# Redistribution of the low-part splits of the normalised activations between GpSimd and VectorE in the attention phase, and a new gate for the transposed-input load

A Trainium2 kernel in raw Bass, reviewed for correctness before it was run.

## The reference

~~~python
import numpy as np
import jax
import jax.numpy as jnp
def _softmax(x, axis=-1):
    return jax.nn.softmax(x, axis=axis)
def _gelu(x):
    return jax.nn.gelu(x, approximate=True)
def _silu(x):
    return jax.nn.silu(x)
def _sigmoid(x):
    return jax.nn.sigmoid(x)
def _layernorm(x, axis=-1, eps=1e-05):
    m = jnp.mean(x, axis=axis, keepdims=True)
    v = jnp.var(x, axis=axis, keepdims=True)
    return (x - m) / jnp.sqrt(v + eps)
def _scatter_add(tgt, idx, src, axis=0):
    return tgt.at[idx].add(src)
def _segment_sum(src, seg, n):
    return jax.ops.segment_sum(src, seg, n)
kernel_name = 'mk_cond_seq_d1_seqx_r2_5cddd0'
def setup_inputs(seed: int=0):
    np.random.seed(seed)
    _w = jnp.asarray
    def _rec_inputs():
        import jax
        import jax.numpy as jnp
        _rk = jax.random.key(seed)
        x = 7.22e-05 + 1 * jax.random.normal(jax.random.fold_in(_rk, 1), (64, 128, 512), jnp.float32)
        _lenS = 128 - jax.random.randint(jax.random.fold_in(_rk, 7), (64,), 0, max(1, 128 // 4) + 1, jnp.int32)
        _lenS2 = 128 - jax.random.randint(jax.random.fold_in(_rk, 8), (64,), 0, max(1, 128 // 4) + 1, jnp.int32)
        cond_1024 = 0.0061147 + 1.02565 * jax.random.normal(jax.random.fold_in(_rk, 11), (64, 512), jnp.float32)
        return (x, cond_1024)
    x, cond_1024 = _rec_inputs()
    def _L0_cond_setup():
        import jax, jax.numpy as jnp
        import numpy as np
        DIM = 512
        MLP_RATIO = 4
        EPS = 1e-06
        def rmsnorm(x, w):
            return x * jax.lax.rsqrt(jnp.mean(x * x, axis=-1, keepdims=True) + EPS) * w
        def film(x, cond, w, b):
            ss = cond @ w + b
            scale, shift = jnp.split(ss, 2, axis=-1)
            return x * (1.0 + scale[:, None, :]) + shift[:, None, :]
        key = jax.random.key(seed)
        ks = jax.random.split(key, 16)
        B, N, D = (4, 1024, DIM)
        H = D * MLP_RATIO
        s = lambda fan_in: 1.0 / np.sqrt(fan_in)
        return {'x': jax.random.normal(ks[0], (B, N, D), jnp.float32), 'cond': jax.random.normal(ks[1], (B, D), jnp.float32), 'norm1_w': jnp.ones((D,), jnp.float32), 'film1_w': jax.random.normal(ks[2], (D, 2 * D), jnp.float32) * s(D), 'film1_b': jnp.zeros((2 * D,), jnp.float32), 'q_w': jax.random.normal(ks[3], (D, D), jnp.float32) * s(D), 'q_b': jnp.zeros((D,), jnp.float32), 'k_w': jax.random.normal(ks[4], (D, D), jnp.float32) * s(D), 'k_b': jnp.zeros((D,), jnp.float32), 'v_w': jax.random.normal(ks[5], (D, D), jnp.float32) * s(D), 'v_b': jnp.zeros((D,), jnp.float32), 'proj_w': jax.random.normal(ks[6], (D, D), jnp.float32) * s(D), 'proj_b': jnp.zeros((D,), jnp.float32), 'norm2_w': jnp.ones((D,), jnp.float32), 'film2_w': jax.random.normal(ks[7], (D, 2 * D), jnp.float32) * s(D), 'film2_b': jnp.zeros((2 * D,), jnp.float32), 'mlp_w1': jax.random.normal(ks[8], (D, H), jnp.float32) * s(D), 'mlp_b1': jnp.zeros((H,), jnp.float32), 'mlp_w2': jax.random.normal(ks[9], (H, D), jnp.float32) * s(H), 'mlp_b2': jnp.zeros((D,), jnp.float32)}
    _L0_cond_all = _L0_cond_setup()
    _L0_cond_in = {k: v for k, v in _L0_cond_all.items() if k in ('norm1_w', 'film1_w', 'film1_b', 'q_w', 'q_b', 'k_w', 'k_b', 'v_w', 'v_b', 'proj_w', 'proj_b', 'norm2_w', 'film2_w', 'film2_b', 'mlp_w1', 'mlp_b1', 'mlp_w2', 'mlp_b2')}
    del _L0_cond_all
    return {'x': x, 'cond_1024': cond_1024, 'L0_cond_norm1_w': _L0_cond_in['norm1_w'], 'L0_cond_film1_w': _L0_cond_in['film1_w'], 'L0_cond_film1_b': _L0_cond_in['film1_b'], 'L0_cond_q_w': _L0_cond_in['q_w'], 'L0_cond_q_b': _L0_cond_in['q_b'], 'L0_cond_k_w': _L0_cond_in['k_w'], 'L0_cond_k_b': _L0_cond_in['k_b'], 'L0_cond_v_w': _L0_cond_in['v_w'], 'L0_cond_v_b': _L0_cond_in['v_b'], 'L0_cond_proj_w': _L0_cond_in['proj_w'], 'L0_cond_proj_b': _L0_cond_in['proj_b'], 'L0_cond_norm2_w': _L0_cond_in['norm2_w'], 'L0_cond_film2_w': _L0_cond_in['film2_w'], 'L0_cond_film2_b': _L0_cond_in['film2_b'], 'L0_cond_mlp_w1': _L0_cond_in['mlp_w1'], 'L0_cond_mlp_b1': _L0_cond_in['mlp_b1'], 'L0_cond_mlp_w2': _L0_cond_in['mlp_w2'], 'L0_cond_mlp_b2': _L0_cond_in['mlp_b2']}
def reference(x, cond_1024, L0_cond_norm1_w, L0_cond_film1_w, L0_cond_film1_b, L0_cond_q_w, L0_cond_q_b, L0_cond_k_w, L0_cond_k_b, L0_cond_v_w, L0_cond_v_b, L0_cond_proj_w, L0_cond_proj_b, L0_cond_norm2_w, L0_cond_film2_w, L0_cond_film2_b, L0_cond_mlp_w1, L0_cond_mlp_b1, L0_cond_mlp_w2, L0_cond_mlp_b2):
    import jax
    import jax.numpy as jnp
    def _L0_cond_ref(x, cond, norm1_w, film1_w, film1_b, q_w, q_b, k_w, k_b, v_w, v_b, proj_w, proj_b, norm2_w, film2_w, film2_b, mlp_w1, mlp_b1, mlp_w2, mlp_b2):
        import jax, jax.numpy as jnp
        import numpy as np
        DIM = 512
        MLP_RATIO = 4
        EPS = 1e-06
        def rmsnorm(x, w):
            return x * jax.lax.rsqrt(jnp.mean(x * x, axis=-1, keepdims=True) + EPS) * w
        def film(x, cond, w, b):
            ss = cond @ w + b
            scale, shift = jnp.split(ss, 2, axis=-1)
            return x * (1.0 + scale[:, None, :]) + shift[:, None, :]
        B, N, D = x.shape
        x_in = x
        h = film(rmsnorm(x, norm1_w), cond, film1_w, film1_b)
        Q = h @ q_w + q_b
        K = h @ k_w + k_b
        V = h @ v_w + v_b
        scores = jnp.einsum('bnd,bmd->bnm', Q, K) * D ** (-0.5)
        attn = jax.nn.softmax(scores, axis=-1)
        out = jnp.einsum('bnm,bmd->bnd', attn, V)
        x = x_in + (out @ proj_w + proj_b)
        x_in = x
        h = film(rmsnorm(x, norm2_w), cond, film2_w, film2_b)
        h = jax.nn.gelu(h @ mlp_w1 + mlp_b1, approximate=False) @ mlp_w2 + mlp_b2
        return x_in + h
    x = _L0_cond_ref(x, cond_1024, L0_cond_norm1_w, L0_cond_film1_w, L0_cond_film1_b, L0_cond_q_w, L0_cond_q_b, L0_cond_k_w, L0_cond_k_b, L0_cond_v_w, L0_cond_v_b, L0_cond_proj_w, L0_cond_proj_b, L0_cond_norm2_w, L0_cond_film2_w, L0_cond_film2_b, L0_cond_mlp_w1, L0_cond_mlp_b1, L0_cond_mlp_w2, L0_cond_mlp_b2)
    return x
_drawn_inputs = setup_inputs
def setup_inputs(seed=0):
    import zlib
    import numpy as np
    out = dict(_drawn_inputs(seed))
    spreads = {'L0_cond_norm1_w': (1.0, 0.2),
     'L0_cond_film1_b': (0.0, 0.1),
     'L0_cond_q_b': (0.0, 0.1),
     'L0_cond_k_b': (0.0, 0.1),
     'L0_cond_v_b': (0.0, 0.1),
     'L0_cond_proj_b': (0.0, 0.1),
     'L0_cond_norm2_w': (1.0, 0.2),
     'L0_cond_film2_b': (0.0, 0.1),
     'L0_cond_mlp_b1': (0.0, 0.1),
     'L0_cond_mlp_b2': (0.0, 0.1)}
    factors = {}
    for name, (base, spread) in spreads.items():
        noise = np.random.default_rng([zlib.crc32(name.encode()), seed]).standard_normal(out[name].shape)
        drawn = base * np.exp(spread * noise) if base else spread * noise
        out[name] = jnp.asarray(drawn.astype(out[name].dtype))
    for name, factor in factors.items():
        out[name] = (out[name] * factor).astype(out[name].dtype)
    return out
~~~

## The kernel before

This version passed the check below.

Parts that the change does not touch are left out, as marked.

~~~python
from contextlib import ExitStack
import concourse.bass as bass
from concourse import mybir
F32 = mybir.dt.float32
F32R = mybir.dt.float32r
BF16 = mybir.dt.bfloat16
ACT = mybir.ActivationFunctionType
ALU = mybir.AluOpType
AX_X = mybir.AxisListType.X
P = 128
EPS = 1e-6
GB = 4
TOK = GB * P
STAGE = 2
def column_map(KD, KH):
    at, out = 0, {}
    for name, n in (("n1", KD), ("f1b", 2 * KD), ("bq", KD), ("bk", KD), ("bv", KD),
                    ("n2", KD), ("f2b", 2 * KD), ("b1", KH)):
        out[name] = (at, at + n)
        at += n
    return out
def split3(hi_a, lo_a, hi_b, lo_b):
    return ((hi_a, hi_b), (hi_a, lo_b), (lo_a, hi_b))
def wait_used(engine, sem, uses):
    if not isinstance(uses, int) or uses > 0:
        engine.wait_ge(sem, uses)
def group_pairs(engine, pairs, body):
# ... lines 28 to 34 left out
def cond_block_kernel(nc, x, xT, cols, rows, condT, wqT, wkT, wvT, wp, f1w, f2w, w1, w2, out, x2):
    B, N, D = x.shape
    H = w1.shape[1]
    KD, KH = D // P, H // P
    GROUPS = B // GB
    PAIRS = GROUPS // 2
    SCALE = float(D) ** -0.5
    assert N == P and KD == GB and D == TOK and KH % 4 == 0
    cmap = column_map(KD, KH)
    with ExitStack() as ctx:
        def tensor(stack, name, shape, dt=F32):
            return stack.enter_context(nc.sbuf_tensor(name, shape, dt))
        def sem(name):
            return ctx.enter_context(nc.semaphore(name))
        def sems(name, n):
            return [sem(f"{name}{i}") for i in range(n)]
        def keep(name, shape, dt=F32):
            return tensor(ctx, name, shape, dt)
        vecs = keep("vecs", [P, cols.shape[1]])
        ident = keep("ident", [P, P])
# ... lines 55 to 74 left out
        with ExitStack() as attn:
            def own(name, shape, dt=F32):
                return tensor(attn, name, shape, dt)
            qk_hi, qk_lo, vp_hi, vp_lo = (own(n, [P, KD, D], F32R) for n in ("qk_hi", "qk_lo", "vp_hi", "vp_lo"))
            film1 = own("film1", [P, 2 * KD, B])
# ... lines 80 to 83 left out
            h = own("h", [P, KD, TOK])
            key_bias = own("key_bias", [P, TOK])
            v_hi, v_lo = own("v_hi", [P, GB, D], F32R), own("v_lo", [P, GB, D], F32R)
            probs = own("probs", [P, GB, P])
            top, exp_bias, den, rden = (own(n, [P, GB]) for n in ("top", "exp_bias", "den", "rden"))
            pT_hi, pT_lo = own("pT_hi", [P, TOK], F32R), own("pT_lo", [P, TOK], F32R)
            with ExitStack() as early:
                condT_sb = tensor(early, "condT", [P, KD, B])
                bv_wide = tensor(early, "bv_wide", [P, KD, P])
                bp_wide = tensor(early, "bp_wide", [P, D])
                one_plus = tensor(early, "one_plus", [P, 2, KD])
            g = own("g", [P, KD, TOK])
        w2_hi, w2_lo = keep("w2_hi", [P, KH, D], F32R), keep("w2_lo", [P, KH, D], F32R)
        act_full = [keep(f"act_full{r}", [P, TOK]) for r in range(2)]
        act_hi = [keep(f"act_hi{r}", [P, TOK], F32R) for r in range(2)]
        act_lo = [keep(f"act_lo{r}", [P, TOK], F32R) for r in range(2)]
        def bank(name, shape):
            return ctx.enter_context(nc.psum_tensor(name, shape, F32))
        ring = [bank(f"ring{r}", [P, D]) for r in range(4)]
        turn = [bank(f"turn{r}", [P, KD, P]) for r in range(2)]
        score = bank("score", [P, GB, P])
        pT = bank("pT", [P, TOK])
        vec = score[:].rearrange("p b t -> p (b t)")
        film_ps = pT[:].rearrange("p (j b) -> p j b", j=2 * KD)
        hidden = [vec, pT[:]]
        loads = ("vecs", "condT", "f1w", "f2w", "bp", "b2")
        loaded = {n: sem("loaded_" + n) for n in loads}
        qk_loaded = sems("qk_loaded", KD)
        ident_zero, ident_done, const_done, bv_wide_done = (
            sem(n) for n in ("ident_zero", "ident_done", "const_done", "bv_wide_done"))
        prod_full, prod_hi, prod_lo = (sems(n, KD) for n in ("prod_full", "prod_hi", "prod_lo"))
        vec_full, vec_read, row_full, row_read = (sem(n) for n in ("vec_full", "vec_read", "row_full", "row_read"))
        film_full, film_read, one_plus_done, bq_bk_done = (
            sem(n) for n in ("film_full", "film_read", "one_plus_done", "bq_bk_done"))
        wv_loaded = sems("wv_loaded", KD)
        weights_hi, weights_lo = sem("weights_hi"), sem("weights_lo")
        ones_r_done = sem("ones_r_done")
        xT_loaded, rstd_hi_done, rstd_lo_done, diag_done, spread, x_scaled, h_done = (
            sem(n) for n in ("xT_loaded", "rstd_hi_done", "rstd_lo_done", "diag_done", "spread", "x_scaled", "h_done"))
        h_last_done = sem("h_last_done")
        x_loaded, stored = ([sems(f"{n}{p}_", GB) for p in range(2)] for n in ("x_loaded", "stored"))
        summed, eps_added, rstd_done, normed, biased = (
            sem(n) for n in ("summed", "eps_added", "rstd_done", "normed", "biased"))
        turn_full, turn_read = sems("turn_full", 2), sems("turn_read", 2)
        coef_ready, h_hi_done, h_lo_done = sem("coef_ready"), sem("h_hi_done"), sem("h_lo_done")
        ring_full, ring_read = sems("ring_full", 4), sems("ring_read", 4)
        key_bias_done, v_hi_done, scored, top_done, bias_done, exp_done = (
            sem(n) for n in ("key_bias_done", "v_hi_done", "scored", "top_done", "bias_done", "exp_done"))
        pT_full, pT_hi_done, pT_read, rden_done = (sem(n) for n in ("pT_full", "pT_hi_done", "pT_read", "rden_done"))
        piece_loaded, piece_hi, pieces_split = sems("piece_loaded", STAGE), sem("piece_hi"), sem("pieces_split")
        hidden_full, hidden_read = sems("hidden_full", 2), sems("hidden_read", 2)
        act_hi_done, act_lo_done, act_used = sems("act_hi_done", 2), sems("act_lo_done", 2), sems("act_used", 2)
        total_full, total_read = sems("total_full", GB), sems("total_read", GB)
        xT_chunks = xT.rearrange("(k p) n -> p k n", p=P)
        x_groups, x2_groups, out_groups = (a.rearrange("(g b) t d -> g t b d", b=GB) for a in (x, x2, out))
        def col(name):
            a, b = cmap[name]
            return vecs[:, a:b]
        def tokens(b):
            return slice(b * P, (b + 1) * P)
        wqT_hi, wqT_lo, wkT_hi, wkT_lo = wvT_hi, wvT_lo, wp_hi, wp_lo = h_hi[1], h_lo[1], v_hi, v_lo
        diag_hi, diag_lo = pT_hi, pT_lo
        h_ring = [h_mlp[b % 2][:] for b in range(GB)]
        def before_mlp(n):
            return isinstance(n, int) and n == GROUPS - 1
        def piece(w_1, w_2, t):
            if t < KH:
                return w_1[:, :, t * P:(t + 1) * P]
            return w_2[:, t - KH, :].rearrange("p (a n) -> p a n", a=KD)
        def stage_of(t):
            return stage[t % STAGE][:].rearrange("p (a n) -> p a n", a=KD)
        W1_AT = {n: range(c * KH // 4, (c + 1) * KH // 4) for c, n in enumerate((0, 1, GROUPS - 2, GROUPS - 1))}
        def w1_pieces(n):
            return W1_AT.get(n, ()) if isinstance(n, int) else ()
        TURN_AT = [5 + 2 * b for b in range(GB)]
        SUM_AT = 3
        block = ctx.enter_context(nc.Block())
        @block.sync
        def _(sp):
            def chunked(a):
                return a.rearrange("(k p) n -> p k n", p=P)
            def load(m, use_source, p, b):
                sp.dma_start(x_in[p][:, b, :], use_source[m][:, b, :]).then_inc(x_loaded[p][b], 16)
            def load_xT(n):
                sp.dma_start(xT_in[:], xT_chunks[:, :, bass.ds(TOK * n, TOK)]).then_inc(xT_loaded, 16)
            def load_piece(t):
                if t >= STAGE:
                    sp.wait_ge(pieces_split, t - STAGE + 1)
                if t < KH:
                    src = w1[:, t * P:(t + 1) * P].rearrange("(k p) n -> p k n", p=P)
                else:
                    src = w2[(t - KH) * P:(t - KH + 1) * P, :].rearrange("p (a n) -> p a n", a=KD)
                sp.dma_start(stage_of(t), src).then_inc(piece_loaded[t % STAGE], 16)
            for k in range(KD):
                sp.dma_start(wqT_sb[:, k, :], wqT[tokens(k), :]).then_inc(qk_loaded[k], 16)
                sp.dma_start(wkT_sb[:, k, :], wkT[tokens(k), :]).then_inc(qk_loaded[k], 16)
            sp.dma_start(vecs[:], cols).then_inc(loaded["vecs"], 16)
            sp.dma_start(condT_sb[:], chunked(condT)).then_inc(loaded["condT"], 16)
            sp.dma_start(f1w_sb[:], chunked(f1w)).then_inc(loaded["f1w"], 16)
            for b in range(GB):
                load(0, x_groups, 0, b)
            for k in range(KD):
                sp.dma_start(wvT_sb[:, k, :], wvT[tokens(k), :]).then_inc(wv_loaded[k], 16)
                sp.dma_start(wp_sb[:, k, :], wp[tokens(k), :]).then_inc(wv_loaded[k], 16)
            load_xT(0)
            sp.dma_start(bp_wide[:], rows[0:1, :].broadcast_to([P, D])).then_inc(loaded["bp"], 16)
            sp.dma_start(b2_wide[:], rows[1:2, :].broadcast_to([P, D])).then_inc(loaded["b2"], 16)
            sp.dma_start(f2w_sb[:], chunked(f2w)).then_inc(loaded["f2w"], 16)
            for b in range(GB):
                load(1, x_groups, 1, b)
            def attention(n, p, i):
                if not before_mlp(n):
                    sp.wait_ge(h_done, (KD - 1) * n + KD - 1)
                    sp.wait_ge(h_last_done, n + 1)
                    load_xT(n + 1)
                for t in w1_pieces(n):
                    load_piece(t)
                if isinstance(i, int) and n == GROUPS - 1:
                    for t in range(KH, KH + STAGE):
                        load_piece(t)
                for b in range(GB):
                    sp.wait_ge(ring_read[b], 3 * n + 3)
                    sp.dma_start(x2_groups[n][:, b, :], x_in[p][:, b, :]).then_inc(stored[p][b], 16)
                if isinstance(i, int) and n == GROUPS - 1:
                    for t in range(KH + STAGE, KH + 2 * STAGE):
                        load_piece(t)
                for b in range(GB):
                    sp.wait_ge(stored[p][b], 16 * i + 16)
                    if isinstance(i, int) and i == PAIRS - 1:
                        load(p, x2_groups, p, b)
                    else:
                        load(n + 2, x_groups, p, b)
            def mlp(n, p, i):
                if isinstance(n, int) and n == 0:
                    for t in range(KH + 2 * STAGE, 2 * KH):
                        load_piece(t)
                for b in range(GB):
                    sp.wait_ge(total_read[b], n + 1)
                    sp.dma_start(out_groups[n][:, b, :], x_in[p][:, b, :]).then_inc(stored[p][b], 16)
                if isinstance(i, int) and i == PAIRS - 1 and p == 0:
                    return
                for b in range(GB):
                    sp.wait_ge(stored[p][b], 16 * (PAIRS + i) + 16)
                    if not (isinstance(i, int) and i == PAIRS - 1):
                        load(n + 2, x2_groups, p, b)
                if isinstance(i, int) and i == PAIRS - 1:
                    for b in range(GB):
                        sp.wait_ge(stored[0][b], 16 * 2 * PAIRS)
            group_pairs(sp, PAIRS, attention)
            group_pairs(sp, PAIRS, mlp)
        @block.gpsimd
        def _(pool):
            nc.gpsimd.memset(ident[:], 0.0).then_inc(ident_zero, 1)
            pool.wait_ge(ident_zero, 1)
            nc.gpsimd.affine_select(out=ident[:], in_=ident[:], compare_op=ALU.not_equal, fill=1.0,
                                    base=0, pattern=[[-1, P]], channel_multiplier=1).then_inc(ident_done, 1)
            nc.gpsimd.memset(ones[:], 1.0).then_inc(const_done, 1)
            nc.gpsimd.memset(minus_half[:], -0.5).then_inc(const_done, 1)
            nc.gpsimd.memset(eps_sum[:], EPS * D).then_inc(const_done, 1)
            pool.wait_ge(const_done, 3)
            nc.gpsimd.tensor_copy(ones_r[:], ones[:]).then_inc(ones_r_done, 1)
            pool.wait_ge(ident_done, 1)
            def norm(m):
                pool.wait_ge(summed, GB * m + GB)
                nc.gpsimd.tensor_tensor(rstd[:], sumsq[:], eps_sum[:].broadcast_to([P, GB]),
                                        ALU.add).then_inc(eps_added, 1)
                pool.wait_ge(eps_added, m + 1)
                nc.gpsimd.tensor_tensor(rstd[:], rstd[:], minus_half[:].broadcast_to([P, GB]),
                                        ALU.pow).then_inc(rstd_done, 1)
            def diagonals(m):
                pool.wait_ge(rstd_done, m + 1)
                nc.gpsimd.tensor_tensor(rstd_hi[:], rstd[:], ones[:, 0:GB], ALU.mult).then_inc(rstd_hi_done, 1)
                pool.wait_ge(rstd_hi_done, m + 1)
                nc.gpsimd.tensor_tensor(rstd_lo[:], rstd[:], rstd_hi[:].bitcast(F32),
                                        ALU.subtract).then_inc(rstd_lo_done, 1)
                for part, diag in ((rstd_hi, diag_hi), (rstd_lo, diag_lo)):
                    if part is rstd_lo:
                        pool.wait_ge(rstd_lo_done, m + 1)
                    nc.gpsimd.tensor_tensor(
                        diag[:].rearrange("p (b t) -> p b t", b=GB), ident[:].unsqueeze(1).broadcast_to([P, GB, P]),
                        part[:].bitcast(F32).unsqueeze(2).broadcast_to([P, GB, P]), ALU.mult).then_inc(diag_done, 1)
            def add_bias(p, row):
                for b in range(GB):
                    last = nc.gpsimd.tensor_tensor(x_in[p][:, b, :], x_in[p][:, b, :], row[:], ALU.add)
                last.then_inc(biased, 1)
            def split_piece(t):
                pool.wait_ge(piece_loaded[t % STAGE], 16 * (t // STAGE) + 16)
                nc.gpsimd.tensor_copy(piece(w1_hi, w2_hi, t), stage_of(t)).then_inc(piece_hi, 1)
                pool.wait_ge(piece_hi, t + 1)
                nc.gpsimd.tensor_tensor(piece(w1_lo, w2_lo, t), stage_of(t), piece(w1_hi, w2_hi, t).bitcast(F32),
                                        ALU.subtract).then_inc(pieces_split, 1)
            def h_low(m, p, k):
                pool.wait_ge(h_hi_done, KD * m + k + 1)
                nc.gpsimd.tensor_tensor(h_lo[p][:, k, :], h[:, k, :], h_hi[p][:, k, :].bitcast(F32),
                                        ALU.subtract).then_inc(h_lo_done, 1)
            def attention(n, p, i):
                norm(n + 1)
                if not before_mlp(n):
                    diagonals(n + 1)
                for t in w1_pieces(n):
                    split_piece(t)
                if before_mlp(n):
                    pool.wait_ge(normed, GB)
                add_bias(1 - p, b2_wide if before_mlp(n) else attn_bias)
                if not before_mlp(n):
                    for k in range(2):
                        h_low(n + 1, 1 - p, k)
            def mlp(n, p, i):
                late = []
                if isinstance(n, int) and n == 0:
                    for b in range(GB):
                        pool.wait_ge(ring_read[b], 3 * GROUPS)
                    for t in range(KH, KH + KH // 2):
                        split_piece(t)
                    late = range(KH + KH // 2, 2 * KH)
                if not (isinstance(n, int) and n == GROUPS - 1):
                    norm(GROUPS + n + 1)
                    for t in late:
                        split_piece(t)
                    pool.wait_ge(normed, GB * (n + 1) + GB)
                    add_bias(1 - p, b2_wide)
            norm(0)
            diagonals(0)
            pool.wait_ge(row_read, 1)
            pool.wait_ge(loaded["b2"], 16)
            add_bias(0, attn_bias)
            pool.wait_ge(film_full, 2)
            group_pairs(pool, PAIRS, attention)
            group_pairs(pool, PAIRS, mlp)
        @block.tensor
        def _(pe):
            def product(bank_ap, steps, full):
                for t, (a, b) in enumerate(steps):
                    mm = pe.matmul(bank_ap, a, b, start=t == 0, stop=t == len(steps) - 1)
                if full is not None:
                    mm.then_inc(full, 1)
            def spread_rstd(m):
                pe.wait_ge(diag_done, 2 * m + 2)
                wait_used(pe, x_scaled, KD * m)
                rows_ps = turn[0][:].rearrange("p k t -> p (k t)")
                pe.matmul(rows_ps, ones_r[:], diag_hi[:], start=True, stop=False)
                pe.matmul(rows_ps, ones_r[:], diag_lo[:], start=False, stop=True).then_inc(spread, 1)
            def transpose_x(n, b):
                r = b % 2
                pe.wait_ge(normed, GB * n + b + 1)
                wait_used(pe, turn_read[r], 2 * n + b // 2)
                for k in range(KD):
                    mm = pe.transpose(turn[r][:, k, :], x_norm[r][:, k * P:(k + 1) * P], ident[:])
                mm.then_inc(turn_full[r], 1)
            def film_product(w, name):
                pe.wait_ge(loaded[name], 16)
                for j in range(2 * KD):
                    product(film_ps[:, j, :], [(w[:, k, tokens(j)], condT_sb[:, k, :]) for k in range(KD)],
                            film_full if j == 2 * KD - 1 else None)
            def setup():
                def weight_product(w, a_hi, a_lo, b_hi, b_lo):
                    for k in range(KD):
                        pe.wait_ge(weights_hi, 2 * (KD * w + k) + 2)
                        pe.wait_ge(weights_lo, 2 * (KD * w + k) + 2)
                        for c in range(KD):
                            if w == 1 and k == 0:
                                pe.wait_ge(prod_lo[c], 1)
                            for t, (a, b) in enumerate(split3(a_hi[:, k, tokens(c)], a_lo[:, k, tokens(c)],
                                                              b_hi[:, k, :], b_lo[:, k, :])):
                                mm = pe.matmul(ring[c][:], a, b, start=k == 0 and t == 0, stop=k == KD - 1 and t == 2)
                            if k == KD - 1:
                                mm.then_inc(prod_full[c], 1)
                weight_product(0, wqT_hi, wqT_lo, wkT_hi, wkT_lo)
                pe.wait_ge(loaded["condT"], 16)
                film_product(f1w_sb, "f1w")
                pe.wait_ge(loaded["vecs"], 16)
                for v, (w, b) in enumerate(((wkT_sb, "bq"), (wqT_sb, "bk"))):
                    for c in range(KD):
                        product(vec[:, v * KD + c:v * KD + c + 1],
                                [(w[:, k, tokens(c)], col(b)[:, k:k + 1]) for k in range(KD)],
                                vec_full if (v, c) == (1, KD - 1) else None)
                pe.wait_ge(ones_r_done, 1)
                spread_rstd(0)
# ... lines 362 to 369 left out
            def g_product(n, p):
                pe.wait_ge(h_hi_done, GB * n + GB)
                for j in range(KD):
                    wait_used(pe, ring_read[j], 3 * n)
# ... lines 374 to 385 left out
            def scores(n):
# ... lines 387 to 393 left out
                for b in range(GB):
                    product(score[:, b, :],
                            [(g[:, k, tokens(b)], h[:, k, tokens(b)]) for k in range(KD)]
                            + [(key_bias[:, tokens(b)], ones[:])], scored if b == GB - 1 else None)
            def transpose_probs(n):
                pe.wait_ge(exp_done, GB * n + GB)
# ... lines 400 to 410 left out
            def attention(n, p, i):
                g_product(n, p)
                v_product(n, p, 0)
                scores(n)
                if not before_mlp(n):
                    spread_rstd(n + 1)
                v_product(n, p, 1)
# ... lines 418 to 429 left out
            def up(n, p, j):
                if j == 0:
                    pe.wait_ge(h_hi_done, GB * (GROUPS + n) + GB)
                    pe.wait_ge(h_lo_done, GB * (GROUPS + n) + GB)
                    if isinstance(n, int) and n == 0:
# ... lines 435 to 441 left out
            def down(n, j):
# ... lines 443 to 446 left out
                if isinstance(n, int) and n == GROUPS - 1 and j == KH - 1:
                    pe.wait_ge(act_lo_done[r], use + 1)
                    for b in range(GB):
# ... lines 450 to 452 left out
                        mm.then_inc(total_full[b], 1)
                    return
                for b in range(GB):
                    if j == 0:
# ... lines 457 to 467 left out
            def mlp(n, p, i):
                last = isinstance(n, int) and n == GROUPS - 1
                up(n, p, 0)
                for j in range(KH):
                    if j + 1 < KH:
                        up(n, p, j + 1)
                    down(n, j)
                    if not last and j in TURN_AT:
                        transpose_x(n + 1, TURN_AT.index(j))
            setup()
# ... lines 478 to 480 left out
        def _(act):
# ... lines 482 to 488 left out
            def modulate_last(m):
# ... lines 490 to 492 left out
                for b in range(GB):
                    last = nc.scalar.activation(h[:, k, tokens(b)], xT_in[:, k, tokens(b)], ACT.Identity,
                                                bias=coef[:, KD + k, b:b + 1], scale=coef[:, k, b:b + 1])
                last.then_inc(h_last_done, 1)
            def h_high(m, p, k):
                if k < KD - 1:
                    act.wait_ge(h_done, (KD - 1) * m + k + 1)
                else:
                    act.wait_ge(h_last_done, m + 1)
                nc.scalar.copy(h_hi[p][:, k, :], h[:, k, :]).then_inc(h_hi_done, 1)
            def h_high_mlp(n, p, b):
                act.wait_ge(turn_read[b % 2], 2 * n + b // 2 + 1)
                nc.scalar.copy(h_hi[p][:, :, tokens(b)], h_ring[b]).then_inc(h_hi_done, 1)
            def modulate(n, b):
                act.wait_ge(turn_full[1], 2 * n + b // 2 + 1)
# ... lines 508 to 519 left out
            def attention(n, p, i):
# ... lines 521 to 533 left out
                if before_mlp(n):
# ... lines 535 to 538 left out
                    modulate(0, 3)
                else:
                    modulate_last(n + 1)
                    h_high(n + 1, 1 - p, 0)
# ... lines 543 to 546 left out
                if before_mlp(n):
                    h_high_mlp(0, 1 - p, 2)
                    v_high(n, 3)
                    h_high_mlp(0, 1 - p, 3)
                else:
                    h_high(n + 1, 1 - p, 2)
                    v_high(n, 3)
                    h_high(n + 1, 1 - p, 3)
            def gelu(n, j):
# ... lines 556 to 559 left out
                elif j == 1:
                    wait_used(act, total_full[GB - 1], n)
                else:
                    act.wait_ge(act_used[1], (KH // 2 - 1) * n + j // 2)
                b1 = col("b1")[:, j:j + 1]
                nc.scalar.activation(act_hi[r][:], hidden[r], ACT.Gelu, bias=b1).then_inc(act_hi_done[r], 1)
                nc.scalar.activation(act_full[r][:], hidden[r], ACT.Gelu, bias=b1).then_inc(hidden_read[r], 1)
            def mlp(n, p, i):
# ... lines 568 to 571 left out
                for j in range(KH):
                    gelu(n, j)
                    if not last and j == SUM_AT:
                        for b in range(GB):
                            sum_squares(GROUPS + n + 1, 1 - p, PAIRS + i + p, b)
                    if not last and j - 1 in TURN_AT:
                        b = TURN_AT.index(j - 1)
                        if b % 2:
                            modulate(n + 1, b)
                    if not last and j - 2 in TURN_AT:
                        b = TURN_AT.index(j - 2)
                        h_high_mlp(n + 1, 1 - p, b)
# ... lines 584 to 606 left out
        def _(dve):
# ... lines 608 to 614 left out
            def modulate_attn(m, k):
                dve.wait_ge(x_scaled, KD * m + k + 1)
                for b in range(GB):
                    last = dve.tensor_scalar(h[:, k, tokens(b)], xT_in[:, k, tokens(b)], coef[:, k, b:b + 1],
                                             coef[:, KD + k, b:b + 1], ALU.mult, ALU.add)
                last.then_inc(h_done, 1)
            def h_low_attn(m, p, k):
                dve.wait_ge(h_hi_done, KD * m + k + 1)
                dve.tensor_tensor(h_lo[p][:, k, :], h[:, k, :], h_hi[p][:, k, :].bitcast(F32),
                                  ALU.subtract).then_inc(h_lo_done, 1)
# ... lines 625 to 639 left out
            def h_low(n, p, b):
                dve.wait_ge(h_hi_done, GB * (GROUPS + n) + b + 1)
                dve.tensor_tensor(h_lo[p][:, :, tokens(b)], h_ring[b], h_hi[p][:, :, tokens(b)].bitcast(F32),
                                  ALU.subtract).then_inc(h_lo_done, 1)
# ... lines 644 to 659 left out
            def setup():
# ... lines 661 to 685 left out
                for k in range(KD):
                    h_low_attn(0, 0, k)
                for c in range(KD):
                    low_part(1, vp_hi, vp_lo, c)
                dve.wait_ge(vec_read, 2)
                dve.wait_ge(bq_bk_done, 1)
                key_terms(0)
                dve.wait_ge(row_full, 1)
                dve.wait_ge(loaded["bp"], 16)
                dve.tensor_tensor(attn_bias[:], vec, bp_wide[:], ALU.add).then_inc(row_read, 1)
                film_coefs(1, film2, "f2b", "n2")
            def key_terms(m):
                dve.wait_ge(h_done, (KD - 1) * m + KD - 1)
                dve.wait_ge(h_last_done, m + 1)
                dve.tensor_scalar(key_bias[:], h[:, 0, :], wq_bk[:, 0:1], bq_bk[:], ALU.mult,
                                  ALU.add).then_inc(key_bias_done, 1)
                for k in range(1, KD):
                    dve.wait_ge(key_bias_done, KD * m + k)
                    dve.scalar_tensor_tensor(key_bias[:], h[:, k, :], wq_bk[:, k:k + 1], key_bias[:],
                                             ALU.mult, ALU.add).then_inc(key_bias_done, 1)
            def v_low(n, b):
                dve.wait_ge(v_hi_done, GB * n + b + 1)
                dve.tensor_tensor(v_lo[:, b, :], ring[b][:], v_hi[:, b, :].bitcast(F32),
                                  ALU.subtract).then_inc(ring_read[b], 1)
            def attention(n, p, i):
                q = 1 - p
                to_mlp = before_mlp(n)
                if to_mlp:
                    normalize(0, q, 0)
                    normalize(0, q, 1)
                v_low(n, 0)
                dve.wait_ge(scored, n + 1)
                dve.tensor_reduce(top[:], score[:], AX_X, ALU.max).then_inc(top_done, 1)
                dve.wait_ge(top_done, n + 1)
                dve.tensor_scalar(exp_bias[:], top[:], -SCALE, None, ALU.mult).then_inc(bias_done, 1)
                if to_mlp:
                    take_coef(GROUPS, film2, 0)
                else:
                    take_coef(n + 1, film1, n + 1)
                if to_mlp:
                    normalize(0, q, 2)
                    modulate(0, 0)
                    normalize(0, q, 3)
                    v_low(n, 1)
                    h_low(0, q, 0)
                else:
                    for k in range(KD):
                        scale_x(n + 1, k)
                    for k in range(KD - 1):
                        modulate_attn(n + 1, k)
                if to_mlp:
                    dve.wait_ge(exp_done, GB * n + GB)
                    dve.reciprocal(rden[:], den[:]).then_inc(rden_done, 1)
                    h_low(0, q, 1)
                    modulate(0, 2)
                dve.wait_ge(pT_hi_done, n + 1)
                dve.tensor_tensor(pT_lo[:], pT[:], pT_hi[:].bitcast(F32), ALU.subtract).then_inc(pT_read, 1)
                if not to_mlp:
                    v_low(n, 1)
                    dve.wait_ge(exp_done, GB * n + GB)
                    dve.reciprocal(rden[:], den[:]).then_inc(rden_done, 1)
                v_low(n, 2)
                if to_mlp:
                    h_low(0, q, 2)
                v_low(n, 3)
                dve.wait_ge(rden_done, n + 1)
                dve.wait_ge(biased, n + 1)
                for b in range(GB):
                    if b == 1:
                        if to_mlp:
                            h_low(0, q, 3)
                        else:
                            for k in (2, 3):
                                h_low_attn(n + 1, q, k)
                    dve.wait_ge(ring_full[b], 3 * n + 3)
                    dve.scalar_tensor_tensor(x_in[p][:, b, :], ring[b][:], rden[:, b:b + 1], x_in[p][:, b, :],
                                             ALU.mult, ALU.add).then_inc(ring_read[b], 1)
                if not to_mlp:
                    key_terms(n + 1)
            def mlp(n, p, i):
                q = 1 - p
                last = isinstance(n, int) and n == GROUPS - 1
                for j in range(KH):
                    r, use = j % 2, KH // 2 * n + j // 2
                    dve.wait_ge(hidden_read[r], use + 1)
                    dve.tensor_tensor(act_lo[r][:], act_full[r][:], act_hi[r][:].bitcast(F32),
                                      ALU.subtract).then_inc(act_lo_done[r], 1)
                    if last:
                        continue
                    if j == TURN_AT[0] - 1:
                        normalize(n + 1, q, 0)
                        normalize(n + 1, q, 1)
                        take_coef(GROUPS + n + 1, film2, n + 1)
                    if j - 1 in TURN_AT:
                        b = TURN_AT.index(j - 1)
                        if b % 2 == 0:
                            modulate(n + 1, b)
                        if b + 2 < GB:
                            normalize(n + 1, q, b + 2)
                    if j - 2 in TURN_AT:
                        b = TURN_AT.index(j - 2)
                        h_low(n + 1, q, b)
                dve.wait_ge(biased, GROUPS + n + 1)
                for b in range(GB):
                    dve.wait_ge(total_full[b], n + 1)
                    dve.tensor_tensor(x_in[p][:, b, :], ring[b][:], x_in[p][:, b, :], ALU.add).then_inc(total_read[b], 1)
            setup()
            group_pairs(dve, PAIRS, attention)
            group_pairs(dve, PAIRS, mlp)
def kernel(**inputs):
    import numpy as np
    import concourse.bacc as bacc
    from concourse.bass_utils import run_bass_kernel_spmd
    def get(name):
        return np.asarray(inputs["L0_cond_" + name])
    def columns(v):
        return v.reshape(-1, P).T
    packed = np.concatenate([columns(get(n)) for n in (
        "norm1_w", "film1_b", "q_b", "k_b", "v_b", "norm2_w", "film2_b", "mlp_b1")], axis=1)
    arrays = {
        "x": np.asarray(inputs["x"]),
        "xT": np.asarray(inputs["x"]).reshape(-1, inputs["x"].shape[-1]).T,
        "cols": packed,
        "rows": np.stack([get("proj_b"), get("mlp_b2")]),
        "condT": np.asarray(inputs["cond_1024"]).T,
        "wqT": get("q_w").T, "wkT": get("k_w").T, "wvT": get("v_w").T, "wp": get("proj_w"),
        "f1w": get("film1_w"), "f2w": get("film2_w"), "w1": get("mlp_w1"), "w2": get("mlp_w2"),
    }
    arrays = {f"{k}_dram": np.ascontiguousarray(v) for k, v in arrays.items()}
    nc = bacc.Bacc("TRN2", target_bir_lowering=False, num_devices=1)
    args = [nc.dram_tensor(k, v.shape, mybir.dt.from_np(v.dtype), kind="ExternalInput").ap()
            for k, v in arrays.items()]
    shape = arrays["x_dram"].shape
    out = nc.dram_tensor("out_dram", shape, F32, kind="ExternalOutput").ap()
    x2 = nc.dram_tensor("x2_scratch", shape, F32, kind="Internal").ap()
    cond_block_kernel(nc, *args, out, x2)
    result = run_bass_kernel_spmd(nc, [arrays], core_ids=[0])
    return result.results[0]["out_dram"]
~~~

## The change

GpSimd splits MLP weight pieces during the first two and last two attention groups, so the change takes the `h_lo` subtractions off it in those groups and gives them to VectorE. In the remaining groups GpSimd keeps the first half of the chunks. The choice goes through a helper, `pool_low(n)`, that both engines consult. The sync queue's next `xT` load is now gated by the single `h_hi_done` count, which implies the two waits it replaces.

~~~diff
--- before.py
+++ after.py
@@ -149,8 +149,10 @@
         def piece(w_1, w_2, t):
             if t < KH:
                 return w_1[:, :, t * P:(t + 1) * P]
             return w_2[:, t - KH, :].rearrange("p (a n) -> p a n", a=KD)
+        def pool_low(n):
+            return () if w1_pieces(n) else range(KD // 2)
         def stage_of(t):
             return stage[t % STAGE][:].rearrange("p (a n) -> p a n", a=KD)
         W1_AT = {n: range(c * KH // 4, (c + 1) * KH // 4) for c, n in enumerate((0, 1, GROUPS - 2, GROUPS - 1))}
         def w1_pieces(n):
@@ -192,10 +194,9 @@
             for b in range(GB):
                 load(1, x_groups, 1, b)
             def attention(n, p, i):
                 if not before_mlp(n):
-                    sp.wait_ge(h_done, (KD - 1) * n + KD - 1)
-                    sp.wait_ge(h_last_done, n + 1)
+                    sp.wait_ge(h_hi_done, GB * n + GB)
                     load_xT(n + 1)
                 for t in w1_pieces(n):
                     load_piece(t)
                 if isinstance(i, int) and n == GROUPS - 1:
@@ -285,9 +286,9 @@
                 if before_mlp(n):
                     pool.wait_ge(normed, GB)
                 add_bias(1 - p, b2_wide if before_mlp(n) else attn_bias)
                 if not before_mlp(n):
-                    for k in range(2):
+                    for k in pool_low(n):
                         h_low(n + 1, 1 - p, k)
             def mlp(n, p, i):
                 late = []
                 if isinstance(n, int) and n == 0:
@@ -754,10 +755,11 @@
                     if b == 1:
                         if to_mlp:
                             h_low(0, q, 3)
                         else:
-                            for k in (2, 3):
-                                h_low_attn(n + 1, q, k)
+                            for k in range(1, KD):
+                                if k not in pool_low(n):
+                                    h_low_attn(n + 1, q, k)
                     dve.wait_ge(ring_full[b], 3 * n + 3)
                     dve.scalar_tensor_tensor(x_in[p][:, b, :], ring[b][:], rden[:, b:b + 1], x_in[p][:, b, :],
                                              ALU.mult, ALU.add).then_inc(ring_read[b], 1)
                 if not to_mlp:
~~~

## The check

The check is the build for the chip, then a run in the instruction-level simulator with its race detector on. The run must end, and the outputs must be finite and agree with the reference within bounds. The ways it can end:

A. it passes
B. a data race: two accesses to the same memory (SBUF, PSUM or DRAM) that nothing orders, a PSUM bank conflict among them
C. a semaphore race: a wait that different increments can meet, or an increment or clear that is not ordered with a wait and can change what the wait sees
D. deadlock or hang: instructions wait on each other for ever, whether the build finds the cycle, the simulator stops, or the run times out
E. NaN or inf turns up in an output or on the way
F. wrong values: finite, but they differ from the reference by more than the check allows
G. a read of memory that was never written or still holds another tile's data, or an access out of bounds
H. the build refuses the kernel: no space, an operand or instruction that the hardware rules do not allow, or a check of the builder such as low-precision accumulation
I. the chip stops the program with an error

## The review, before the run

The sizes are B = 64 and GB = 4, so GROUPS = 16, PAIRS = 8 and KD = 4. `W1_AT` has keys 0, 1, 14 and 15. `pool_low(n)` is therefore empty for n = 0, 1, 14 and 15, and `range(2)` for n = 2..13, symbolic n included, because `w1_pieces` returns `()` for a non-integer. The helper names `w1_pieces` before its definition, but it is called only later, so that is safe.

**h_lo and h_lo_done (least trust).** Each transition n → n+1 for n = 0..14 must produce four chunks of `h_lo[1 - p]` and four increments. Before the change GpSimd did k = 0, 1 and VectorE did k = 2, 3.
- Middle groups: GpSimd does 0 and 1. VectorE runs `for k in range(1, KD)` with `if k not in pool_low(n)`, which leaves 2 and 3. All four chunks are covered.
- n = 0, 1, 14: GpSimd runs `for k in pool_low(n)` over nothing. VectorE starts at 1 and does 1, 2, 3. Nobody does k = 0.

The rest of VectorE's `attention` is in view and holds no other `h_low_attn`. The parts left out are unchanged and the old split was already complete, so no hidden line supplies chunk 0.

**Counts.** Setup gives 4 through `for k in range(KD): h_low_attn(0, 0, k)`. Transition 0 adds 3, making 7, where group 1 needs 8.
- The TensorE wait in the attention products is in left-out lines. Two engines feed this semaphore in no fixed order, so only a full-count wait of the form `GB * n + GB` could have been sound.
- With that wait TensorE stops in group 1 at 7 of 8. VectorE's next increments come late in `attention(1)`, behind `v_low(1, 0)` and `scored`, both of which need TensorE. GpSimd adds none at n = 1. Nothing can supply the eighth increment.
- A visible wait closes the case in any event. `up` at j = 0 has `pe.wait_ge(h_lo_done, GB * (GROUPS + n) + GB)`, which is 68 for n = 0. The attention total is 4 + 12·4 + 3·3 = 61, and the first MLP group's four `h_low` calls make 65. Later `h_low` calls sit in VectorE's `mlp`, behind `hidden_read`, which needs `up`.

Stale data would matter only if TensorE read `h_lo[1][:, 0, :]`, which still holds `wvT_lo` from setup. The full-count wait stops it first.

**xT_in reload.** `sp.wait_ge(h_hi_done, GB * n + GB)` replaces waits on `h_done` and `h_last_done`. `h_high` for k = 0..2 waits for `h_done` up to 3n + 3, and for k = 3 it waits for `h_last_done` n + 1. ScalarE makes all four copies. The new wait thus implies both old ones, and the readers of `xT_in` are done. The copies for group n are issued in `attention(n - 1)` and need nothing from the sync queue's `attention(n)`, so no cycle arises.

**VectorE writing chunk 1.** The write comes after the `ring_full[0]` wait for 3n + 3, when TensorE has finished the setup products that read `h_lo[1]` as `wvT_lo`. `h_low_attn` waits for its own `h_hi_done` count. The later overwrite of `h[:, 1]` on VectorE comes after its wait for `scored`, which TensorE raises only after its own full-count `h_lo_done` wait. This is safe.

**GpSimd running ahead.** Without `h_low` at n = 0, GpSimd reaches `norm(2)` sooner. That waits for `summed`, which depends on x group 2 being loaded after group 0 is stored. The store follows the last `ring_read` of group 0, so `diag_hi`, which is `pT_hi`, is free by then. This is safe.

**Build, banks, numerics.** No tensor, dtype or PSUM bank is added. `h_low_attn` is an existing call with a new k. The arithmetic of a chunk that is produced does not change.

A: 2%, B: 2%, C: 1%, D: 92%, E: 0.5%, F: 1.5%, G: 0.5%, H: 0.3%, I: 0.2%

Forecast: D

## The result

The version deadlocked.

~~~text
DeadlockException: Deadlock detected!
simulate(): machine quiescent with 58 timeline(s) still parked — deadlock:
  core 0 I-114: parked on SemWait { wait: SyncWait { sync_type: semaphore, id: 198, ant_name: Some("pieces_split"), wait_mode: sem_ge_imm, wait_value: Some(5), wait_reg: None }, receive_overhead_ns: 0 }
  core 0 I-1303: parked on DeviceAcquire { device: Engine { engine: PE, component: WAIT_STAGE }, role: OTHER, parts: DeviceParts { mask: 65535, mode: 0 } }
  core 0 I-1303: parked on SemWait { wait: SyncWait { sync_type: semaphore, id: 176, ant_name: Some("h_lo_done"), wait_mode: sem_ge_imm, wait_value: Some(8), wait_reg: None }, receive_overhead_ns: 29 }
  core 0 I-1304: parked on DeviceAcquire { device: Engine { engine: PE, component: WAIT_STAGE }, role: OTHER, parts: DeviceParts { mask: 65535, mode: 0 } }
  core 0 I-1305: parked on DeviceAcquire { device: Engine { engine: PE, component: WAIT_STAGE }, role: OTHER, parts: DeviceParts { mask: 65535, mode: 0 } }
  core 0 I-1306: parked on DeviceAcquire { device: Engine { engine: PE, component: WAIT_STAGE }, role: OTHER, parts: DeviceParts { mask: 65535, mode: 0 } }
  core 0 I-1308: parked on DeviceAcquire { device: Engine { engine: PE, component: WAIT_STAGE }, role: OTHER, parts: DeviceParts { mask: 65535, mode: 0 } }
  core 0 I-1309: parked on DeviceAcquire { device: Engine { engine: PE, component: WAIT_STAGE }, role: OTHER, parts: DeviceParts { mask: 65535, mode: 0 } }
  core 0 I-1310: parked on DeviceAcquire { device: Engine { engine: PE, component: WAIT_STAGE }, role: OTHER, parts: DeviceParts { mask: 65535, mode: 0 } }
  core 0 I-1311: parked on DeviceAcquire { device: Engine { engine: PE, component: WAIT_STAGE }, role: OTHER, parts: DeviceParts { mask: 65535, mode: 0 } }
  core 0 I-1320: parked on DeviceAcquire { device: Engine { engine: PE, component: WAIT_STAGE }, role: OTHER, parts: DeviceParts { mask: 65535
~~~

## The repair

A later version passed the same check. Against the failing version:

~~~diff
--- before.py
+++ after.py
@@ -742,18 +742,21 @@
                 dve.wait_ge(pT_hi_done, n + 1)
                 dve.tensor_tensor(pT_lo[:], pT[:], pT_hi[:].bitcast(F32), ALU.subtract).then_inc(pT_read, 1)
                 if not to_mlp:
                     v_low(n, 1)
                     dve.wait_ge(exp_done, GB * n + GB)
                     dve.reciprocal(rden[:], den[:]).then_inc(rden_done, 1)
                 v_low(n, 2)
                 if to_mlp:
                     h_low(0, q, 2)
+                else:
+                    if not pool_low(n):
+                        h_low_attn(n + 1, q, 0)
                 v_low(n, 3)
                 dve.wait_ge(rden_done, n + 1)
                 dve.wait_ge(biased, n + 1)
                 for b in range(GB):
                     if b == 1:
                         if to_mlp:
                             h_low(0, q, 3)
                         else:
                             for k in range(1, KD):
~~~

## Why

**The fault.** Each transition n → n+1 must fill four chunks of `h_lo[1 - p]`, each with one increment of `h_lo_done`. Two loops share them.
- GpSimd runs `for k in pool_low(n):`.
- VectorE runs `for k in range(1, KD):` under `if k not in pool_low(n):`.

Where `pool_low(n)` is `range(KD // 2)`, the two loops cover 0, 1 and 2, 3. Where it is `()`, for n = 0, 1 and 14, GpSimd does nothing and VectorE does 1, 2, 3. Chunk 0 is neither written nor counted.

**How the message comes about.** The counts, in code order:
- VectorE's setup runs `h_low_attn(0, 0, k)` for four k, so the count is 4.
- VectorE's `attention(0)` adds 3, making 7. GpSimd's `attention(0)` adds none.
- TensorE waits for 8. With four counts per group this is group 1's full count, `GB * 1 + GB`. The only printed `h_lo_done` wait on that engine, in `up`, starts at 68, so I-1303 comes from a left-out line of the attention products.
- GpSimd adds none at n = 1.
- VectorE's next increments are in `attention(1)`, in the `b == 1` branch. They follow `dve.wait_ge(scored, n + 1)` and the b = 0 wait `dve.wait_ge(ring_full[b], 3 * n + 3)`, and TensorE supplies both.

TensorE therefore holds at 7 of 8, and VectorE's next increment stands behind work that TensorE has not yet done. The tool prints the wait, though not the count reached, as I-1303 parked on `h_lo_done` with `wait_value: Some(8)`. The visible `WAIT_STAGE` entries are on PE, I-1303 itself among them, and look like instructions held at the same stage.

I-114, parked on `pieces_split` at 5, fits a consequence. `load_piece(t)` waits for `t - STAGE + 1`, so t = 6, which belongs to `W1_AT[1]` = 4..7. In `attention(1)` GpSimd reaches `split_piece(4)` only after `norm(2)` and `diagonals(2)`. If I-114 is that load, the sync queue had already passed the new gate `sp.wait_ge(h_hi_done, GB * n + GB)` at n = 1.

**The repair.** The lines that matter are the `else:` branch with `if not pool_low(n):` and `h_low_attn(n + 1, q, 0)`. The condition holds only where `pool_low(n)` is empty, so VectorE takes chunk 0 exactly where GpSimd does not. Every transition then yields four chunks and four increments. The 16 attention groups give 64, and the first MLP group brings 68, which `up` asks for.

This is a cure: both the data and the count are supplied. Lowering the wait would only have let TensorE read `h_lo[1][:, 0, :]` with setup's `wvT_lo` still in it.

The new write is placed after `v_low(n, 2)`. That needs TensorE's value products of group n, which follow setup's products, so at n = 0 the old contents are no longer needed. The repair leaves the new `xT` gate, the `range(1, KD)` loop and `pool_low` as they were, and that version passed.

**Not settled.** The listing is cut off, so where GpSimd, VectorE and ScalarE were parked is not shown. The exact line of the TensorE wait is left out above.

## On a chip

It would do harm on a chip: the eighth increment is never issued, so TensorE's wait could never be met and the run would hang until the timeout. This rests on the count in the code and on the Trainium skill's "Debugging Trainium Hangs", which lists unsatisfiable semaphore waits as a cause of hangs; it was not run on a chip.

## The review in hindsight

The review was right in letter and cause. The deciding step was to list, for each n, which k each engine takes when `pool_low(n)` is empty: "Nobody does k = 0." It then carried the count to "TensorE stops in group 1 at 7 of 8", the same value of 8 that the tool prints.

The TensorE wait in the attention products is left out above. The review inferred its form from two engines feeding one semaphore, and added a second case from the visible wait in `up`: 65 against 68. Neither count could have been reached, so the forecast did not rest on the hidden line alone.

Its clearance of the `xT` gate, of VectorE writing chunk 1 and of GpSimd running ahead is consistent with the later version, which keeps all three and passed.

## What to carry to other kernels

When work is moved between engines by a condition, list the indices each engine takes for every value of the condition, and check that together they cover the range exactly once. Then compare the increments per trip with what the waits advance per trip, in the first, the middle and the last trips separately. A trip that supplies one count too few hangs a consumer that waits for the full count when everything able to raise the count stands behind that consumer.
